# A change to a kernel

A Trainium2 kernel in raw Bass. Each change is traced through the code before it is run; then its result is given, and at the end why.

## The inputs

The reference program's inputs, by name, type and shape:

~~~text
L0_attn_x: float32 [8, 256, 128]
L0_attn_W_q: float32 [128, 128]
L0_attn_W_k: float32 [128, 128]
L0_attn_W_v: float32 [128, 128]
L0_attn_W_o: float32 [128, 128]
L0_ffn_gate_w: float32 [8, 128]
L0_ffn_shared_gate: float32 [256, 128]
L0_ffn_shared_up: float32 [256, 128]
L0_ffn_shared_down: float32 [128, 256]
L0_ffn_r_gate: float32 [8, 256, 128]
L0_ffn_r_up: float32 [8, 256, 128]
L0_ffn_r_down: float32 [8, 128, 256]
~~~

## The kernel

This version passes the check below. Parts that the changes do not touch are left out, as marked.

~~~python
from contextlib import ExitStack
import concourse.bass as bass
from concourse import mybir
from concourse.alu_op_type import AluOpType as ALU
import numpy as np
ACT = mybir.ActivationFunctionType
AX = mybir.AxisListType
F32 = mybir.dt.float32
BF16 = mybir.dt.bfloat16
I32 = mybir.dt.int32
U32 = mybir.dt.uint32
P = 128
D = 128
B, L = 8, 256
H, DH = 16, 8
F = 256
E = 8
N = B * L
TILES = N // P
CHUNK = 4
CHUNKS = TILES // CHUNK
SLOT_TILES = TILES + E - 1
FIRST = (4, 12)
STEP = [(slice(0, f), slice(f, TILES)) for f in FIRST]
BEFORE_RSTD = 3
HELD = 4
SURE = FIRST[1] - (E - 1)
LOADS = [(0, 2), (2, SURE), (SURE, 8), (8, 12), (12, 16), (16, 20), (20, SLOT_TILES)]
HOME = [f + E - 1 for f in FIRST]
PIECES = [(0, 2), (2, 4), (4, 8), (8, 12), (12, 14), (14, TILES)]
LOAD_OF = [k for k, (j0, j1) in enumerate(LOADS) for j in range(j0, j1)]
ROW = D + 1
EPS = 1e-5
KROWS = 64
MCOL = 6 * DH
QUADS = H // 4
def build(nc, x_in, wqkv_in, wo_in, wgate_in, shgu_in, shdn_in, rgu_in, rdn_in, tab_in, tabb_in, out):
    ctx = ExitStack()
    with ctx:
        def sb(name, shape, dt):
            return ctx.enter_context(nc.sbuf_tensor(name, shape, dt))
        def sem(name):
            return ctx.enter_context(nc.semaphore(name))
        def sems(name, n):
            return [sem(f"{name}{i}") for i in range(n)]
        x = sb("x", [P, TILES, D], F32)
        wqkv = sb("wqkv", [D, 3 * D], F32)
# ... lines 48 to 68 left out
        spare_no = tab[:, o + TILES:TAB_COLS]
        identb = tabb[:, 0:P]
        upper = tabb[:, P:2 * P]
        onesb = tabb[:, 2 * P:3 * P]
# ... lines 73 to 111 left out
        xs_dram = nc.dram_tensor("xs_sorted", (SLOT_TILES * P, ROW), F32, kind="Internal").ap()
        xs_slots = xs_dram.rearrange("(j p) d -> p j d", p=P)
        y_dram = nc.dram_tensor("y_by_token", (N + SLOT_TILES * P, D), F32, kind="Internal").ap()
# ... lines 115 to 122 left out
        rem = sb("rem", [P, 2, 2 * D], F32)
        parts = [sb(f"parts{u}", [P, 2, 2, 2, H // 2, KROWS], BF16) for u in range(2)]
        qkT = [sb(f"qkT{u}", [P, 2, 2, H // 4, L], BF16) for u in range(2)]
        vstage = sb("vstage", [P, 2, 2, D], F32)
        vx = [sb(f"vx{u}", [P, 2, H, 32], F32) for u in range(2)]
        negmax = sb("negmax", [P, 2, 2, H], F32)
        mrem = sb("mrem", [P, 2, H // 2], F32)
        probs = sb("probs", [P, 8, 2 * L], F32)
        pvs = sb("pvs", [P, 2, L], F32)
# ... lines 132 to 134 left out
        bank = [ctx.enter_context(nc.psum_tensor(f"bank{i}", [P, 512], F32)) for i in range(8)]
        work, sbank, stbank, pvbank = bank[0:2], bank[2:4], bank[4:7], bank[7]
        gate_bank, up_bank, down_bank, rank_bank = bank[4:6], bank[6:8], bank[1], bank[2]
        gT_bank, gu_bank, hT_bank, ry_bank = bank[4:6], bank[6:8], bank[3], bank[2]
        logits_bank = ((bank[3], bank[7]), (bank[3], bank[0]))
        rank = rank_bank[:, 0:(TILES + 1) * E]
        def logits_of(n, b):
            s = STEP[n][b]
            return logits_bank[n][b][:, 0:(s.stop - s.start) * E]
        def turned_bank(n, c):
            return bank[2 * n + c % 2]
        x_loaded = sems("x_loaded", CHUNKS)
        gate_loaded = sem("gate_loaded")
        tab_loaded, shw_loaded, rw_loaded, aw_loaded = (sem(n) for n in ("tab_loaded", "shw_loaded", "rw_loaded", "aw_loaded"))
        consts_set, buffers_cleared, slots_set, slots_cleared = (sem(n) for n in ("consts_set", "buffers_cleared", "slots_set", "slots_cleared"))
        ln_stats, ln_rstd, xn_ready = sem("ln_stats"), sem("ln_rstd"), sem("xn_ready")
        xT_filled, xT_copied = sem("xT_filled"), sem("xT_copied")
        lg_filled = sem("lg_filled")
        top_ready, tanh_ready, score_ready, onehot_ready = (sem(n) for n in ("top_ready", "tanh_ready", "score_ready", "onehot_ready"))
        rank_filled, slot_ready = sem("rank_filled"), sem("slot_ready")
        xs_ready, scattered = sems("xs_ready", 2), sems("scattered", 2)
        expert_ready = sem("expert_ready")
        sg_filled, su_filled, ssilu, sh_ready, sy_filled, sy_added = (sem(n) for n in ("sg_filled", "su_filled", "ssilu", "sh_ready", "sy_filled", "sy_added"))
        xg_loaded = sems("xg_loaded", len(LOADS))
        gT_filled, gT_copied, gu_filled, rsilu, rh_ready = (sem(n) for n in ("gT_filled", "gT_copied", "gu_filled", "rsilu", "rh_ready"))
        hT_filled, hT_copied, ry_filled, ys_ready = (sem(n) for n in ("hT_filled", "hT_copied", "ry_filled", "ys_ready"))
        y_scattered, y_loaded = sems("y_scattered", 2), sems("y_loaded", len(PIECES))
        ffn_added, out_stored = sem("ffn_added"), sem("out_stored")
        dve_step, pool_step = sem("dve_step"), sem("pool_step")
        uses = ["qkv0", "qkv1", "mb", "back", "oT", "wo", "ma", "xT"]
        lag = dict(qkv0=2, qkv1=2, back=-1, mb=0, oT=-1, wo=-1, ma=1, xT=3)
        filled = {n: sem("filled_" + n) for n in uses}
        emptied = {n: sem("emptied_" + n) for n in uses}
        a_stats, a_rstd, a_xn = sem("a_stats"), sem("a_rstd"), sem("a_xn")
        roped, rotated, part1, rem_ready, part2, part3, vx_ready = (sem(n) for n in ("roped", "rotated", "part1", "rem_ready", "part2", "part3", "vx_ready"))
        s_filled, s_reduced, m_split = sem("s_filled"), sem("s_reduced"), sem("m_split")
        qk_turned = [sems(f"qk_turned{half}", 2) for half in range(2)]
        st_filled, exp_done, pv_done, pv_copied = sem("st_filled"), sem("exp_done"), sem("pv_done"), sem("pv_copied")
        o_ready = sem("o_ready")
        class Steps:
            def __init__(self, eng, s):
                self.eng, self.s, self.n = eng, s, 0
            def note(self, ins):
                ins.then_inc(self.s, 1)
                self.n += 1
            def link(self, ins):
                ins.then_inc(self.s, 1)
                self.n += 1
                self.eng.wait_ge(self.s, self.n)
        HH = H // 2
        AHEAD = 5
        def part_at(u, t, q, rows):
            return parts[u][:, t, :, q, :, rows]
        def by_half(a_):
            return a_.rearrange("p (f h d) -> p f h d", f=2, d=DH)
        class Turn:
            def __init__(self, i):
                self.i, self.u, self.v = i, i % 2, 1 - i % 2
                has = lambda k: 0 <= i + k < B
                self.e, self.m, self.pr, self.nx, self.nx2, self.f = (has(k) for k in (0, 1, 2, 3, 4, -1))
            def unit(self, n):
                k = n + H - HH + AHEAD
                b, half, k = (self.i + k // H, k % H // HH, k % HH)
                return (b, half, k) if 0 <= b < B else None
            def early(self, late):
                c = self.i - late - (B - CHUNKS)
                return c if 0 <= c < CHUNKS - 1 else None
        def work_of(name):
            return work[uses.index(name) % 2]
        def st_bank(i, h):
            return (H * i + h) % 3
        def attention(turn):
            for i in range(-2, B + 1):
                turn(Turn(i))
        def routed(turn):
            for j in range(-1, SLOT_TILES + 1):
                turn(j, j % 2, lambda d, j=j: 0 <= j + d < SLOT_TILES)
        block = ctx.enter_context(nc.Block())
        @block.sync
        def _(sp):
            def turn_rows(b, half, t):
                u, s = b % 2, slice(t * P, (t + 1) * P)
                sp.wait_ge(part3, 2 * b + t + 1)
                if b >= 2:
                    sp.wait_ge(st_filled, H * (b - 2) + HH * (half + 1))
                sp.dma_start_transpose(
                    qkT[u][:, half, :, :, s].rearrange("p q r s -> p (q r) s"),
                    parts[u][:, t, half].rearrange("p q h c -> p (q h c)")).then_inc(qk_turned[half][u], 16)
            def attention_rows(batches):
                for b in batches:
                    for half in range(2):
                        for t in range(2):
                            turn_rows(b, half, t)
            xv = x_in.rearrange("p (c i d) -> c p i d", i=CHUNK, d=D)
            sp.dma_start(x[:, 0:CHUNK, :], xv[0]).then_inc(x_loaded[0], 16)
            sp.dma_start(tab[:], tab_in).then_inc(tab_loaded, 16)
            sp.dma_start(tabb[:], tabb_in).then_inc(tab_loaded, 16)
            sp.dma_start(wgate[:], wgate_in).then_inc(gate_loaded, 16)
            for c in range(1, CHUNKS):
                sp.dma_start(x[:, c * CHUNK:(c + 1) * CHUNK, :], xv[c]).then_inc(x_loaded[c], 16)
            sp.dma_start(shgu[:], shgu_in).then_inc(shw_loaded, 16)
            sp.dma_start(shdn[:], shdn_in).then_inc(shw_loaded, 16)
            sp.wait_ge(slots_set, 1)
            sp.dma_start(xs_slots, xg[:]).then_inc(slots_cleared, 16)
            sp.dma_start(rgu[:], rgu_in).then_inc(rw_loaded, 16)
            sp.dma_start(rdn[:], rdn_in).then_inc(rw_loaded, 16)
            sp.dma_start(wqkv[:], wqkv_in).then_inc(aw_loaded, 16)
            sp.dma_start(wo[:], wo_in).then_inc(aw_loaded, 16)
            for n in range(2):
                for k, (j0, j1) in enumerate(LOADS):
                    if k == 0:
                        sp.wait_ge(scattered[0], 16 * sum(FIRST[:n + 1]))
                    if j0 == (0, SURE)[n]:
                        sp.wait_ge(scattered[1], 16 * sum(TILES - f for f in FIRST[:n + 1]))
                    sp.dma_start(xg[:, j0:j1, :], xs_slots[:, j0:j1, :]).then_inc(xg_loaded[k], 16)
                if n == 0:
                    for k in range(len(LOADS)):
                        sp.wait_ge(xg_loaded[k], 16)
                    sp.dma_start(xs_slots[:, :, D:ROW].bitcast(I32), spare[:].unsqueeze(2), allow_slow_non_contiguous=True).then_inc(slots_cleared, 16)
                yv = y_dram[0:N, :].rearrange("(p i) d -> p i d", i=TILES)
                for k, (i0, i1) in enumerate(PIECES):
                    if i0 == 0:
# ... lines 257 to 270 left out
        def _(pool):
# ... lines 272 to 276 left out
            def ffn_rstd(n, c):
                pool.wait_ge(ln_stats, n * CHUNKS + c + 1)
                s = slice(c * CHUNK, (c + 1) * CHUNK)
                st.link(g.tensor_scalar_add(rstd[:, s], meanvar[:, s, 1], EPS))
                g.tensor_tensor(rstd[:, s], rstd[:, s], neghalf[:, s], ALU.pow).then_inc(ln_rstd, 1)
            def scatter(n, b, tiles):
                pool.wait_ge(slot_ready, 2 * n + b + 1)
                pool.wait_ge(slots_cleared, 16 * (n + 1))
                first = STEP[n][b].start
                done = sum(STEP[m][b].stop - STEP[m][b].start for m in range(n))
                for i in tiles:
                    pool.wait_ge(xs_ready[b], done + i - first + 1)
                    g.indirect_dma_start(
                        xs_dram, bass.IndirectOffsetOnAxis(ap=slot[:, i:i + 1], axis=0), xs[:, i, :], None,
                        bounds_check=SLOT_TILES * P - 1, oob_is_err=False).then_inc(scattered[b], 16)
            def scatter_results(n):
                for j in range(SLOT_TILES):
                    pool.wait_ge(xg_loaded[LOAD_OF[j]], 16 * (n + 1))
                    pool.wait_ge(ys_ready, n * SLOT_TILES + j + 1)
                    g.indirect_dma_start(
                        y_dram, bass.IndirectOffsetOnAxis(ap=xg[:, j, D:ROW].bitcast(U32), axis=0), ys[:, j, :], None,
                        bounds_check=N + SLOT_TILES * P - 1, oob_is_err=False).then_inc(y_scattered[int(j >= HOME[n])], 16)
                    if n == 0:
                        beside_routed(j)
# ... lines 301 to 308 left out
            for u in range(2):
# ... lines 310 to 312 left out
                for t in range(2):
                    g.memset(part_at(u, t, 1, slice(MCOL, MCOL + 3)), 1.0).then_inc(consts_set, 1)
            def turn(T, piece=None):
                i, u, v = T.i, T.u, T.v
                def split_max(b, half):
                    w, h0 = b % 2, half * HH
                    pool.wait_ge(s_reduced, H * b + HH * half + HH)
                    m = negmax[:, w, :, h0:h0 + HH]
                    mc = [parts[w][:, :, half, 0, :, MCOL + k] for k in range(3)]
                    st.link(g.tensor_copy(mc[0], m))
                    st.link(g.tensor_tensor(mrem[:], m, mc[0], ALU.subtract))
                    st.link(g.tensor_copy(mc[1], mrem[:]))
                    g.tensor_tensor(mc[2], mrem[:], mc[1], ALU.subtract).then_inc(m_split, 1)
                def clear_max_parts():
                    pool.wait_ge(filled["mb"], i + 1)
                    for t in range(2):
                        g.memset(part_at(u, t, 0, slice(MCOL, MCOL + 3)), 0.0)
                def rotate(t):
                    pool.wait_ge(roped, 2 * (i + 2) + t + 1)
                    g.tensor_tensor(rot[:, t, :], rc[:, t, :], rs[:, t, :], ALU.add).then_inc(rotated, 1)
                def remainder(t):
                    pool.wait_ge(part1, 2 * (i + 2) + t + 1)
                    for q in range(2):
                        cols = slice(q * D, (q + 1) * D)
                        ins = g.tensor_tensor(by_half(rem[:, t, cols]), by_half(rot[:, t, cols]), part_at(u, t, q, slice(2 * DH, 3 * DH)), ALU.subtract)
                    ins.then_inc(rem_ready, 1)
                def third(t):
                    pool.wait_ge(part2, 2 * (i + 2) + t + 1)
                    for q, at in ((0, 3), (1, 0)):
                        ins = g.tensor_tensor(
                            part_at(u, t, q, slice(at * DH, (at + 1) * DH)), by_half(rem[:, t, q * D:(q + 1) * D]),
                            part_at(u, t, q, slice(5 * DH, 6 * DH)), ALU.subtract)
                    ins.then_inc(part3, 1)
                def values(t):
                    vs = vstage[:, v, t, :].rearrange("p (f s g d) -> p f s g d", f=2, s=2, g=4)
                    vd = vx[v][:, t].rearrange("p (f s g) c -> p f s g c", f=2, s=2)
                    for k in range(2):
                        ins = g.tensor_copy(vd[:, :, k, :, k * DH:(k + 1) * DH], vs[:, :, k])
                    if t == 1:
                        ins.then_inc(vx_ready, 1)
                def inverse_std():
                    pool.wait_ge(a_stats, i + 4)
                    st.link(g.tensor_scalar_add(rstd2[:, v, :], meanvar2[:, v, :, 1], EPS))
                    g.tensor_tensor(rstd2[:, v, :], rstd2[:, v, :], neghalf[:, 0:2], ALU.pow).then_inc(a_rstd, 1)
                def normalise_rows(t):
                    pool.wait_ge(a_rstd, i + 4)
                    g.tensor_scalar(xn2[:, v, t, :], x[:, 2 * (i + 3) + t, :], meanvar2[:, v, t, 0:1], rstd2[:, v, t:t + 1],
                                    ALU.subtract, ALU.mult).then_inc(a_xn, 1)
                def spread_values():
                    pool.wait_ge(emptied["qkv1"], i + 2)
                    if i >= 1:
                        pool.wait_ge(pv_done, 4 * i)
                    values(0)
                    values(1)
                if piece == "deviation":
                    inverse_std()
                    return
                if i == -2:
                    return
                if i == -1:
                    rotate(0)
                    rotate(1)
                    remainder(0)
                    remainder(1)
                    third(0)
                    third(1)
                    spread_values()
                    split_max(0, 0)
                    inverse_std()
                    normalise_rows(0)
                    normalise_rows(1)
                    return
                if T.e:
                    split_max(i, 1)
                if T.pr:
                    rotate(0)
                    rotate(1)
                    clear_max_parts()
                if T.nx:
                    inverse_std()
                if T.pr:
                    remainder(0)
                if T.nx:
                    normalise_rows(0)
                if T.pr:
                    remainder(1)
                if T.nx:
                    normalise_rows(1)
                if T.pr:
                    third(0)
                if T.m:
                    split_max(i + 1, 0)
                if T.pr:
                    third(1)
                if T.m:
                    spread_values()
                if T.early(0) is not None:
                    ffn_rstd(1, T.early(0))
            def beside_routed(j):
                if j == 13:
                    turn(Turn(-3), "deviation")
                if j == 15:
                    turn(Turn(-2), "deviation")
# ... lines 416 to 423 left out
        def _(act):
            a = nc.scalar
            def copy_chunk(n, c):
                act.wait_ge(xT_filled, n * CHUNKS + c + 1)
                a.copy(xnT[:, c * 512:(c + 1) * 512], turned_bank(n, c)[:]).then_inc(xT_copied, 1)
            def tanh(n, b):
                act.wait_ge(top_ready, 2 * n + b + 1)
                a.activation(tanh_half[:, STEP[n][b]], top[:, STEP[n][b]], ACT.Tanh, scale=0.5).then_inc(tanh_ready, 1)
            def scale(n, b, tiles):
                act.wait_ge(score_ready, 2 * n + b + 1)
                for i in tiles:
                    a.activation(xs[:, i, 0:D], xn[:, i, :], ACT.Copy, scale=score[:, i:i + 1]).then_inc(xs_ready[b], 1)
            def silu(n, c):
                act.wait_ge(sg_filled, n * CHUNKS + c + 1)
                if n * CHUNKS + c:
                    act.wait_ge(sh_ready, n * CHUNKS + c)
                for k in range(2):
                    ins = a.activation(sgate[:, k, :], gate_bank[k][:], ACT.Silu)
                    ins.then_inc(ssilu, 1)
            def ffn(n):
# ... lines 444 to 465 left out
                def copy_gT(j):
                    act.wait_ge(gT_filled, r + j + 1)
                    a.copy(xgT[:, j % 2, :], gT_bank[j % 2][:, 0:P]).then_inc(gT_copied, 1)
                def turn(j, u, has):
                    if has(1):
                        act.wait_ge(gu_filled, r + j + 2)
                        if r + j + 1 >= 2:
                            act.wait_ge(rh_ready, r + j)
                        a.activation(rsg[:, 1 - u, :], gu_bank[1 - u][:, 0:F], ACT.Silu).then_inc(rsilu, 1)
                    if has(3):
                        copy_gT(j + 3)
                    if has(0):
                        act.wait_ge(hT_filled, r + j + 1)
                        if r + j >= 2:
                            act.wait_ge(ry_filled, r + j - 1)
                        a.copy(rhT[:, u, :, :].rearrange("p k s -> p (k s)"), hT_bank[:, 0:2 * P]).then_inc(hT_copied, 1)
                    if n == 0 and j >= 21 and j < 23:
                        attention_turn(Turn(-2), j - 21)
# ... lines 484 to 486 left out
            def attention_turn(T, piece=None):
                i, u, v = T.i, T.u, T.v
                def exponentials(h):
                    act.wait_ge(st_filled, 16 * i + h + 1)
                    if i >= 1 or h >= 8:
                        act.wait_ge(pv_done, 4 * i + (h // 4 - 1))
                    a.activation(probs[:, h % 8, :], stbank[st_bank(i, h)][:], ACT.Exp, scale=float(DH) ** -0.5).then_inc(exp_done, 1)
                def copy_queries(name):
                    w, seq, half = (u, i, 1) if name == "mb" else (v, i + 1, 0)
                    act.wait_ge(filled[name], seq + 1)
                    a.copy(qkT[w][:, half, 0].rearrange("p r s -> p (r s)"), work_of(name)[:].bitcast(BF16)).then_inc(emptied[name], 1)
                def part(t, rows, src, into, ready, done):
                    act.wait_ge(ready, 2 * (i + 2) + t + 1)
                    if ready is rotated and i >= 0:
                        act.wait_ge(filled["mb"], i + 1)
                    for q in range(2):
                        part_of = by_half(src[:, t, q * D:(q + 1) * D])
                        dst = part_at(u, t, q, slice(0, MCOL)).rearrange("p f h (s d) -> p f h s d", s=6)[:, :, :, into[q], :]
                        ins = a.copy(dst, part_of.unsqueeze(3).to_broadcast([P, 2, HH, rows, DH]))
                    ins.then_inc(done, 1)
                def copy_turned():
                    act.wait_ge(filled["xT"], i + 4)
                    a.copy(xnT2[:, v, :], work_of("xT")[:, 0:L]).then_inc(emptied["xT"], 1)
                first = lambda t: part(t, 3, rot, (slice(0, 6, 2), slice(1, 4)), rotated, part1)
                second = lambda t: part(t, 2, rem, (slice(1, 6, 4), slice(4, 6)), rem_ready, part2)
                if piece is not None:
                    first(piece)
                    return
                if i == -2:
                    second(0)
                    second(1)
                    copy_turned()
                    return
                for n in range(H):
                    if T.e:
                        exponentials(n)
                    if i == -1 and n == 10:
                        a.activation(table_use[:, 1:2], neghalf[:, 0:1], ACT.Exp)
                    if n == 2 and T.f:
                        act.wait_ge(pv_done, 4 * i)
                        a.copy(pvs[:].rearrange("p f s -> p (f s)"), pvbank[:]).then_inc(pv_copied, 1)
                    if i == B and n == 4:
                        silu(1, 0)
                    if n == 4 and T.pr:
                        first(0)
                    if n == 6 and T.pr:
                        first(1)
                    if n == 7 and T.pr:
                        second(0)
                    if n == (8 if i == -1 else 9) and T.pr:
                        second(1)
                    if n == 8 and T.f:
                        act.wait_ge(filled["oT"], i)
                        a.copy(oT[:], work_of("oT")[:, 0:L]).then_inc(emptied["oT"], 1)
                    if n == 12 and T.m:
                        copy_queries("ma")
                    if n == 14 and T.nx and i >= 0:
                        copy_turned()
                    if i == B - 1 and n == 11:
                        tanh(1, 0)
                    if i == B and n == 0:
                        a.activation(table_use[:, 2:3], neghalf[:, 0:1], ACT.Silu)
                        scale(1, 0, range(HELD))
            act.wait_ge(consts_set, 2)
            a.activation(table_use[:, 0:1], neghalf[:, 0:1], ACT.Silu)
            for u in range(2):
                a.copy(parts[u][:].bitcast(F32).rearrange("p t f q h c -> p (t f q h c)"), zero[:].to_broadcast([P, 2048])).then_inc(buffers_cleared, 1)
            ffn(0)
            attention(attention_turn)
            ffn(1)
        @block.vector
        def _(dve):
            v_ = nc.vector
            st = Steps(dve, dve_step)
            def normalise(o_, x_, mv, r_):
                return v_.tensor_scalar(o_, x_, mv, r_, ALU.subtract, ALU.mult)
            def moments(n, c):
                if n == 0:
                    dve.wait_ge(x_loaded[c], 16)
                else:
                    dve.wait_ge(emptied["wo"], 2 * c + 2)
                for i in range(c * CHUNK, (c + 1) * CHUNK):
                    ins = v_.bn_stats(stats[:, i, :], x[:, i, :])
                st.link(ins)
                for i in range(c * CHUNK, (c + 1) * CHUNK):
                    ins = v_.bn_aggr(meanvar[:, i, :], stats[:, i, :])
                ins.then_inc(ln_stats, 1)
            def normalise_chunk(n, c):
                dve.wait_ge(ln_rstd, n * CHUNKS + c + 1)
                for i in range(c * CHUNK, (c + 1) * CHUNK):
                    ins = normalise(xn[:, i, :], x[:, i, :], meanvar[:, i, 0:1], rstd[:, i:i + 1])
                    ins.then_inc(xn_ready, 1)
            def copy_chunk(n, c):
                dve.wait_ge(xT_filled, n * CHUNKS + c + 1)
                v_.tensor_copy(xnT[:, c * 512:(c + 1) * 512], turned_bank(n, c)[:]).then_inc(xT_copied, 1)
# ... lines 582 to 595 left out
            def weigh(n, b):
                s = STEP[n][b]
                dve.wait_ge(tanh_ready, 2 * n + b + 1)
                v_.tensor_scalar(score[:, s], tanh_half[:, s], 0.5, 0.5, ALU.mult, ALU.add).then_inc(score_ready, 1)
            def place(n, b):
# ... lines 601 to 622 left out
                lo = 1 + b
                st.note(v_.tensor_tensor(further[:], starts[:, lo + 1, :], starts[:, lo, :], ALU.subtract))
                st.link(v_.tensor_tensor(slot8[:, s, :], ranks[:, s, :], by_tile(starts[:, lo, :]), ALU.add))
                st.link(v_.tensor_tensor(past[:, s, :], slot8[:, s, :], by_tile(limit[:, lo, :]), ALU.is_ge))
# ... lines 627 to 631 left out
            def find_experts(n):
                st.link(v_.tensor_tensor(ended[:], flat_limit.unsqueeze(1).to_broadcast([1, SLOT_TILES, 3 * E]),
                                         tile_row[0:1, :].unsqueeze(2).to_broadcast([1, SLOT_TILES, 3 * E]), ALU.is_le))
                st.link(v_.tensor_reduce(expertf[:], ended[:], AX.X, ALU.add))
                st.link(v_.tensor_copy(expert[:], expertf[:]))
                v_.tensor_scalar(expert[:], expert[:], E - 1, None, ALU.bitwise_and).then_inc(expert_ready, 1)
            flat_limit = limit[0:1, 1:4, :].rearrange("p s e -> p (s e)")
            def shared_hidden(n, c):
                k0 = n * CHUNKS + c
                dve.wait_ge(ssilu, 2 * k0 + 2)
                if k0 >= 2:
                    dve.wait_ge(sy_filled, k0 - 1)
                for k in range(2):
                    dve.wait_ge(su_filled, 2 * k0 + k + 1)
                    ins = v_.tensor_tensor(sh[:, c % 2, k, :], sgate[:, k, :], up_bank[k][:], ALU.mult)
                ins.then_inc(sh_ready, 1)
            def ffn(n):
                def shared_add(c):
                    dve.wait_ge(sy_filled, n * CHUNKS + c + 1)
                    s = slice(c * CHUNK, (c + 1) * CHUNK)
                    xc = x[:, s, :].rearrange("p i d -> p (i d)")
                    v_.scalar_tensor_tensor(out=xc, in0=down_bank[:], scalar=0.5, in1=xc, op0=ALU.mult, op1=ALU.add).then_inc(sy_added, 1)
# ... lines 654 to 685 left out
                def turn(j, u, has):
                    if has(1):
                        dve.wait_ge(rsilu, r + j + 2)
                        if r + j >= 1:
                            dve.wait_ge(hT_filled, r + j)
                        v_.tensor_tensor(rh[:, 1 - u, :], rsg[:, 1 - u, :], gu_bank[1 - u][:, F:2 * F], ALU.mult).then_inc(rh_ready, 1)
                    if has(-1):
                        dve.wait_ge(ry_filled, r + j)
                        v_.tensor_copy(ys[:, j - 1, :], ry_bank[:, 0:D]).then_inc(ys_ready, 1)
                    if n == 0:
                        beside_routed(j)
# ... lines 697 to 700 left out
            def add_experts(n, k):
                i0, i1 = PIECES[k]
                if i0 == 0:
                    dve.wait_ge(sy_added, CHUNKS * (n + 1))
                dve.wait_ge(y_loaded[k], 16 * (n + 1))
                v_.scalar_tensor_tensor(out=x[:, i0:i1, :], in0=yg[:, i0:i1, :], scalar=0.5, in1=x[:, i0:i1, :],
                                        op0=ALU.mult, op1=ALU.add).then_inc(ffn_added, i1 - i0)
            def turn(T, piece=None):
                i, u, v = T.i, T.u, T.v
                def copy_queries(name):
                    w, seq, half = (u, i, 1) if name == "mb" else (v, i + 1, 0)
                    dve.wait_ge(filled[name], seq + 1)
                    v_.tensor_copy(qkT[w][:, half, 0].rearrange("p r s -> p (r s)"), work_of(name)[:].bitcast(BF16)).then_inc(emptied[name], 1)
                def maxima(b, half, k):
                    w, h0 = b % 2, half * HH
                    dve.wait_ge(s_filled, H * b + HH * half + k + 1)
                    v_.tensor_reduce(negmax[:, w, :, h0 + k], sbank[(h0 + k) % 2][:].rearrange("p (t s) -> p t s", t=2),
                                     AX.X, ALU.max, negate=True).then_inc(s_reduced, 1)
                def rope(t):
                    name = f"qkv{t}"
                    dve.wait_ge(filled[name], i + 3)
                    if i >= -1:
                        dve.wait_ge(rotated, 2 * (i + 1) + t + 1)
                    bk = work_of(name)
                    qk = bk[:, 0:2 * D]
                    heads = lambda a_: a_.rearrange("p (h d) -> p h d", d=DH)
                    pairs = lambda a_: a_.rearrange("p (h r two) -> p h r two", r=DH // 2, two=2)
                    sn = sin[:, t, :].rearrange("p (r two) -> p r two", two=2)
                    v_.tensor_tensor(heads(rc[:, t, :]), heads(qk), cos[:, t, :].unsqueeze(1).to_broadcast([P, 2 * H, DH]), ALU.mult)
                    for odd in range(2):
                        ins = v_.tensor_tensor(pairs(rs[:, t, :])[:, :, :, odd], pairs(qk)[:, :, :, 1 - odd],
                                               sn[:, :, odd].unsqueeze(1).to_broadcast([P, 2 * H, DH // 2]), ALU.mult)
                    ins.then_inc(roped, 1)
                    if i >= 0:
                        dve.wait_ge(vx_ready, i + 1)
                    v_.tensor_copy(vstage[:, u, t, :], bk[:, 2 * D:3 * D]).then_inc(emptied[name], 1)
                def tile(t, w=1):
                    return x[:, bass.ds(t, w), :].rearrange("p a d -> p (a d)")
                def moments_of(k, w):
                    dve.wait_ge(ffn_added, 2 * (i + k) + 2)
                    for t in range(2):
                        ins = v_.bn_stats(stats2[:, t, :], tile(2 * (i + k) + t))
                    st.link(ins)
                    for t in range(2):
                        ins = v_.bn_aggr(meanvar2[:, w, t, :], stats2[:, t, :])
                    ins.then_inc(a_stats, 1)
# ... lines 747 to 757 left out
                def normalise_batch():
                    dve.wait_ge(a_rstd, i + 4)
                    for t in range(2):
                        ins = normalise(xn2[:, v, t, :], tile(2 * (i + 3) + t), meanvar2[:, v, t, 0:1], rstd2[:, v, t:t + 1])
                        ins.then_inc(a_xn, 1)
                def add_attention():
                    dve.wait_ge(filled["wo"], i)
                    v_.tensor_tensor(tile(2 * (i - 1), 2), work_of("wo")[:, 0:L], tile(2 * (i - 1), 2), ALU.add).then_inc(emptied["wo"], 1)
                def copy_turned():
                    dve.wait_ge(filled["xT"], i + 4)
                    v_.tensor_copy(xnT2[:, v, :], work_of("xT")[:, 0:L]).then_inc(emptied["xT"], 1)
                if piece == "rows":
                    add_experts(0, i + 3)
                    moments_of(3, v)
# ... lines 772 to 778 left out
                def rotate(t):
                    dve.wait_ge(roped, t + 1)
                    v_.tensor_tensor(rot[:, t, :], rc[:, t, :], rs[:, t, :], ALU.add).then_inc(rotated, 1)
                def remainder(t):
                    dve.wait_ge(part1, t + 1)
                    for q in range(2):
                        cols = slice(q * D, (q + 1) * D)
                        ins = v_.tensor_tensor(by_half(rem[:, t, cols]), by_half(rot[:, t, cols]), part_at(u, t, q, slice(2 * DH, 3 * DH)), ALU.subtract)
                    ins.then_inc(rem_ready, 1)
                def third(t):
                    dve.wait_ge(part2, t + 1)
                    for q, at in ((0, 3), (1, 0)):
                        ins = v_.tensor_tensor(
                            part_at(u, t, q, slice(at * DH, (at + 1) * DH)), by_half(rem[:, t, q * D:(q + 1) * D]),
                            part_at(u, t, q, slice(5 * DH, 6 * DH)), ALU.subtract)
                    ins.then_inc(part3, 1)
                if piece == "rope":
                    rope(0)
                    return
                if piece == "rotate":
                    rotate(0)
                    rope(1)
                    return
                if piece == "rotate on":
                    rotate(1)
                    return
                if piece == "remainder":
                    remainder(0)
                    return
                if i == -2:
                    remainder(1)
                    third(0)
                    third(1)
                    return
                if i == -1:
                    rope(0)
                    rope(1)
                for n in range(H):
                    if T.unit(n):
                        maxima(*T.unit(n))
                    if i == 0 and n == 9:
                        add_experts(0, 3)
                    if n == 13 and 0 <= i <= 1:
                        add_experts(0, i + 4)
                    if n == (4 if i == B - 1 else 10) and T.early(1) is not None:
                        normalise_chunk(1, T.early(1))
                    if i == B - 1 and n == 4:
                        copy_chunk(1, 0)
                        copy_chunk(1, 1)
                    if i == B - 1 and n == 6:
                        copy_chunk(1, 2)
                    if i == B - 1 and n == 9:
                        choose(1, 0)
                    if i == B - 1 and n == 13:
                        weigh(1, 0)
                        place(1, 0)
                    if n == 15 and T.early(0) is not None:
                        moments(1, T.early(0))
                    if i == -1 and n == 10:
                        add_experts(0, 2)
                        moments_of(3, v)
                    if n == 2 and T.pr and i >= 0:
                        rope(0)
                    if n == 4 and T.pr and i >= 0:
                        rope(1)
                    if n == (4 if i == B else 7) and T.f:
                        divide()
                    if i == B and n == 5:
                        shared_hidden(1, 0)
                    if n == 5 and T.e:
                        copy_queries("mb")
                    if n == 12 and T.f:
                        add_attention()
                    if n == 15 and i == -1:
                        copy_turned()
                    if n == 15 and T.nx2:
                        moments_of(4, u)
            def beside_routed(j):
                if j == 15:
                    turn(Turn(-3), "rows")
                if j == 16:
                    turn(Turn(-2), "rows")
                if j == 17:
                    turn(Turn(-3), "normalise")
                if j == 18:
                    turn(Turn(-3), "turned")
                if j == 19:
                    turn(Turn(-2), "rope")
                if j == 20:
                    turn(Turn(-2), "rotate")
                if j == 21:
# ... lines 870 to 884 left out
        def _(pe):
            t_ = nc.tensor
            def mm(o_, l, r, start=True, stop=True, **k):
                return t_.matmul(o_, l, r, start=start, stop=stop, **k)
            def turn_chunk(n, c):
                pe.wait_ge(xn_ready, (n * CHUNKS + c + 1) * CHUNK)
                if c >= 2:
                    pe.wait_ge(xT_copied, n * CHUNKS + c - 1)
                for i in range(CHUNK):
                    ins = t_.transpose(turned_bank(n, c)[:, i * P:(i + 1) * P], xn[:, c * CHUNK + i, :], ident)
                ins.then_inc(xT_filled, 1)
            def logits(n, c):
                if n == 0 and c == 0:
                    pe.wait_ge(gate_loaded, 16)
                pe.wait_ge(xT_copied, n * CHUNKS + c + 1 + (n == 1 and c == 0))
                b = int(c * CHUNK >= FIRST[n])
                for i in range(c * CHUNK, (c + 1) * CHUNK):
                    at = (i - STEP[n][b].start) * E
                    ins = mm(logits_of(n, b)[:, at:at + E], xnT[:, i * P:(i + 1) * P], wgate[:])
                if (c + 1) * CHUNK == STEP[n][b].stop:
                    ins.then_inc(lg_filled, 1)
# ... lines 906 to 917 left out
            def shared_gate(n, c, halves=range(2)):
                k0 = n * CHUNKS + c
                if k0:
                    pe.wait_ge(ssilu, 2 * k0)
                for k in halves:
                    ins = mm(gate_bank[k][:], shgu[:, k * P:(k + 1) * P], xnT[:, c * 512:(c + 1) * 512])
                if k:
                    ins.then_inc(sg_filled, 1)
            def shared_up(n, c):
                k0 = n * CHUNKS + c
                if k0:
                    pe.wait_ge(sh_ready, k0)
                for k in range(2):
                    mm(up_bank[k][:], shgu[:, F + k * P:F + (k + 1) * P], xnT[:, c * 512:(c + 1) * 512]).then_inc(su_filled, 1)
            def shared_down(n, c):
                k0 = n * CHUNKS + c
                pe.wait_ge(sh_ready, k0 + 1)
                if k0:
                    pe.wait_ge(sy_added, k0)
                for i in range(CHUNK):
                    for k in range(2):
                        ins = mm(down_bank[:, i * P:(i + 1) * P], sh[:, c % 2, k, i * P:(i + 1) * P], shdn[:, k, :],
                                 start=(k == 0), stop=(k == 1))
                ins.then_inc(sy_filled, 1)
            def ffn(n):
# ... lines 943 to 979 left out
                pe.load(expert_regs, expert[0:1, :])
                experts = [t_.snap(r_, min_val=0, max_val=E - 1) for r_ in expert_regs]
                shared_down(n, 3)
                r = n * SLOT_TILES
                if n == 0:
                    pe.wait_ge(rw_loaded, 32)
                def turn_g(j):
                    if j < 2 or LOAD_OF[j] != LOAD_OF[j - 1]:
                        pe.wait_ge(xg_loaded[LOAD_OF[j]], 16 * (n + 1))
                    if r + j >= 2:
                        pe.wait_ge(gT_copied, r + j - 1)
                    t_.transpose(gT_bank[j % 2][:, 0:P], xg[:, j, 0:D], ident).then_inc(gT_filled, 1)
                def turn(j, u, has):
                    if has(1):
# ... lines 994 to 999 left out
                    if has(0):
# ... lines 1001 to 1003 left out
                        for k in range(2):
                            ins = t_.transpose(hT_bank[:, k * P:(k + 1) * P], rh[:, u, k * P:(k + 1) * P], ident)
                        ins.then_inc(hT_filled, 1)
                    if has(-1):
# ... lines 1008 to 1011 left out
                        for k in range(2):
                            ins = mm(ry_bank[:, 0:D], rhT[:, v, k, :], rdn[:, bass.ds(experts[j - 1] * (2 * D) + k * D, D)], start=(k == 0), stop=(k == 1))
                        ins.then_inc(ry_filled, 1)
                    if n == 0 and j == 18:
                        pe.wait_ge(sy_added, CHUNKS)
                        attention_turn(Turn(-3), "rows")
                    if n == 0 and j == 19:
                        pe.wait_ge(aw_loaded, 32)
                        attention_turn(Turn(-2), "project")
                turn_g(0)
                turn_g(1)
                routed(turn)
            def attention_turn(T, piece=None):
                i, u, v = T.i, T.u, T.v
                def work_bank(name):
                    at = uses.index(name)
                    for back in range(2, 3 * len(uses), 2):
                        before_ = uses[(at - back) % len(uses)]
                        seq = i - (back - at + len(uses) - 1) // len(uses) + lag[before_]
                        if 0 <= seq < B:
                            pe.wait_ge(emptied[before_], seq + 1)
                            break
                    return work_of(name)
                def turn_parts(name):
                    w, half = (u, 1) if name == "mb" else (v, 0)
                    to = work_bank(name)[:].bitcast(BF16)
                    for pair in range(4):
                        for t in range(2):
                            at = (2 * pair + t) * P
                            ins = t_.transpose(to[:, at:at + P], parts[w][:, t, half, 0, 2 * pair:2 * pair + 2, :].rearrange("p a c -> p (a c)"), identb)
                    ins.then_inc(filled[name], 1)
                def scores(b, half, k):
                    at = H * b + HH * half + k
                    if k == 0:
                        pe.wait_ge(qk_turned[half][b % 2], 32 * (b // 2 + 1))
                    if at >= 2:
                        pe.wait_ge(s_reduced, at - 1)
                def score_part(b, half, k, t):
                    rows, at = slice(k % 2 * KROWS, (k % 2 + 1) * KROWS), H * b + HH * half + k
                    ins = mm(sbank[at % 2][:, t * L:(t + 1) * L], qkT[b % 2][rows, half, 0, k // 2, t * P:(t + 1) * P], qkT[b % 2][rows, half, 1, k // 2, :])
                    if t:
                        ins.then_inc(s_filled, 1)
                def scores_t(h):
                    if h % HH == 0:
                        pe.wait_ge(emptied[("ma", "mb")[h // HH]], i + 1)
                    if H * i + h >= 3:
                        pe.wait_ge(exp_done, H * i + h - 2)
                def score_t_part(h, k):
                    rows, half, r = slice(h % 2 * KROWS, (h % 2 + 1) * KROWS), h // HH, h % HH // 2
                    ins = mm(stbank[st_bank(i, h)][:, k * L:(k + 1) * L], qkT[u][rows, half, 1, r, k * P:(k + 1) * P], qkT[u][rows, half, 0, r, :])
                    if k:
                        ins.then_inc(st_filled, 1)
                def values(b, k):
                    if k == 0:
                        pe.wait_ge(vx_ready, b + 1)
                        if b >= 1:
                            pe.wait_ge(pv_copied, b)
                    pe.wait_ge(exp_done, H * b + 4 * k + 4)
                    f_, s2 = k // 2, k % 2
                    for c in range(2):
                        for g in range(4):
                            h = 4 * k + g
                            ins = mm(pvbank[32 * g:32 * g + 32, f_ * L:(f_ + 1) * L], vx[b % 2][:, c, h, :],
                                     probs[:, h % 8, c * L:(c + 1) * L], start=(s2 == 0 and c == 0), stop=(s2 == 1 and c == 1))
                    ins.then_inc(pv_done, 1)
                def unread(n):
                    if n < 7:
                        to = work[1]
                        pe.wait_ge(emptied["wo"], i - 1)
                    elif n < 10:
                        to = bank[2]
                        pe.wait_ge(xT_copied, CHUNKS + 3)
                    else:
                        to = work[0]
                        pe.wait_ge(emptied["oT"], i)
                    mm(to[:, 0:TABB_COLS], onesb, tabb[:])
                def project(t):
                    w = work_bank(f"qkv{t}")
                    if t == 0:
                        pe.wait_ge(emptied["xT"], i + 3)
                    mm(w[:, 0:3 * D], xnT2[:, u, t * P:(t + 1) * P], wqkv[:]).then_inc(filled[f"qkv{t}"], 1)
                def turn_back():
                    w = work_bank("back")
                    pe.wait_ge(pv_copied, i)
                    for c in range(4):
                        ins = t_.transpose(w[:, c * P:(c + 1) * P], pvs[:, c % 2, (c // 2) * P:(c // 2 + 1) * P], ident)
                    ins.then_inc(filled["back"], 1)
                def turn_out():
                    w = work_bank("oT")
                    pe.wait_ge(emptied["back"], i)
                    for t in range(2):
                        ins = t_.transpose(w[:, t * P:(t + 1) * P], oatt[:, t, :], ident)
                    ins.then_inc(filled["oT"], 1)
                def project_out():
                    w = work_bank("wo")
                    pe.wait_ge(emptied["oT"], i)
                    for t in range(2):
                        ins = mm(w[:, t * P:(t + 1) * P], oT[:, t * P:(t + 1) * P], wo[:])
                    ins.then_inc(filled["wo"], 1)
                def turn_normalised():
                    w = work_bank("xT")
                    pe.wait_ge(a_xn, 2 * (i + 3) + 2)
                    for t in range(2):
                        ins = t_.transpose(w[:, t * P:(t + 1) * P], xn2[:, v, t, :], ident)
                    ins.then_inc(filled["xT"], 1)
                if piece == "rows":
                    turn_normalised()
                    return
                if piece == "project":
                    project(0)
                    project(1)
                    return
                if i == -2:
                    turn_normalised()
                    return
                if i == -1:
                    project(0)
                    project(1)
                for n in range(H):
                    unit = T.unit(n)
                    if unit:
                        scores(*unit)
                        score_part(*unit, 0)
                    if T.e:
                        scores_t(n)
                        score_t_part(n, 0)
                    if unit:
                        score_part(*unit, 1)
                    if T.e:
                        score_t_part(n, 1)
                    if i == B - 1 and n == 4:
                        for c in range(2):
                            pe.wait_ge(s_reduced, H * B)
                            turn_chunk(1, c)
                    if i == B - 1 and n == 6:
                        turn_chunk(1, 2)
                    if i == B - 1 and n in (7, 8, 9):
                        logits(1, n - 7)
                    if i == B - 1 and n == 13:
                        count(1, 0)
                    if i == B and n == 4:
                        pe.wait_ge(exp_done, H * B)
                        shared_gate(1, 0)
                    if i == B and n == 6:
                        pe.wait_ge(pv_copied, B)
                        shared_up(1, 0)
                    if n == 2 and T.f:
                        values(i - 1, 3)
                    if n in (1, 3) and T.pr and i >= 0:
                        project(n // 2)
                    if n == 5 and T.e:
                        pe.wait_ge(m_split, 2 * i + 2)
                        turn_parts("mb")
                    if n in (6, 10, 14) and T.e:
# ... lines 1166 to 1174 left out
                    if n == 13 and T.m:
                        pe.wait_ge(m_split, 2 * (i + 1) + 1)
                        turn_parts("ma")
                    if n == 15 and T.nx:
# ... lines 1179 to 1185 left out
TAB_COLS = P + 4 * DH + 4 * E + 2 * E * E + E + SLOT_TILES + TILES + SLOT_TILES
TABB_COLS = 3 * P
def tables():
# ... lines 1189 to 1194 left out
    row = lambda a: np.tile(np.asarray(a, f).reshape(1, -1), (P, 1))
# ... lines 1196 to 1201 left out
def kernel(L0_attn_x, L0_attn_W_q, L0_attn_W_k, L0_attn_W_v, L0_attn_W_o, L0_ffn_gate_w, L0_ffn_shared_gate,
# ... lines 1203 to 1223 left out
    aps = [nc.dram_tensor("in_" + k, v.shape, mybir.dt.from_np(v.dtype), kind="ExternalInput").ap() for k, v in arrays.items()]
    out = nc.dram_tensor("out_x", (P, TILES * D), F32, kind="ExternalOutput").ap()
# ... lines 1226 to 1229 left out
~~~

## The check

Each version is built for the chip and then run in the instruction-level simulator with its race detector on. The run must end, and the outputs must be finite and agree with the reference within bounds. A version can fail by a data race, a semaphore race, a deadlock, NaN or inf, wrong values, a read of memory that it has not written, or a refusal by the build. The simulator fills memory that was never written with NaN and refuses most reads of bytes that still belong to an earlier tile. The race detector takes semaphore waits and drains, with what follows from them, as order. Queue order serves between TensorE's matmuls and transposes, except in the row-tile case below; on another engine it does not order a compute instruction's write after an earlier compute instruction's read, whatever the distance. It also counts as data races, when nothing orders them, two engines on one PSUM bank and 32-partition quadrant, reads included; two matmuls from different row tiles of one tiling mode into one bank and quadrant; and two Pool instructions in which different Q7 cores both read or both write the same 16 partitions, the cores being counted from each operand's start partition. A wait on an engine's compute instruction covers its earlier compute instructions. Most reads of SBUF or PSUM bytes last written under another tensor's name are refused, padding included.

## Change 1, to the kernel above

~~~diff
--- before.py
+++ after.py
@@ -171,6 +171,7 @@
         qk_turned = [sems(f"qk_turned{half}", 2) for half in range(2)]
         st_filled, exp_done, pv_done, pv_copied = sem("st_filled"), sem("exp_done"), sem("pv_done"), sem("pv_copied")
         o_ready = sem("o_ready")
+        first_turned, first_by_act, first_by_dve = (sem(n) for n in ("first_turned", "first_by_act", "first_by_dve"))
         class Steps:
             def __init__(self, eng, s):
                 self.eng, self.s, self.n = eng, s, 0
@@ -199,6 +200,9 @@
             def early(self, late):
                 c = self.i - late - (B - CHUNKS)
                 return c if 0 <= c < CHUNKS - 1 else None
+        def first_turns(t, q):
+            rows = qkT[0][:, 0, q, :, t * P:(t + 1) * P]
+            return rows, stbank[t][:].bitcast(BF16)[:, q * 512:(q + 1) * 512].rearrange("p (r s) -> p r s", r=4)
         def work_of(name):
             return work[uses.index(name) % 2]
         def st_bank(i, h):
@@ -222,7 +226,7 @@
                     parts[u][:, t, half].rearrange("p q h c -> p (q h c)")).then_inc(qk_turned[half][u], 16)
             def attention_rows(batches):
                 for b in batches:
-                    for half in range(2):
+                    for half in range(int(b == 0), 2):
                         for t in range(2):
                             turn_rows(b, half, t)
             xv = x_in.rearrange("p (c i d) -> c p i d", i=CHUNK, d=D)
@@ -377,7 +381,6 @@
                     third(0)
                     third(1)
                     spread_values()
-                    split_max(0, 0)
                     inverse_std()
                     normalise_rows(0)
                     normalise_rows(1)
@@ -516,6 +519,11 @@
                     second(0)
                     second(1)
                     copy_turned()
+                    for t in range(2):
+                        act.wait_ge(first_turned, t + 1)
+                        for q in range(2 - t):
+                            to, src = first_turns(t, q)
+                            a.copy(to, src).then_inc(first_by_act, 1)
                     return
                 for n in range(H):
                     if T.e:
@@ -810,8 +818,19 @@
                     third(0)
                     third(1)
                     return
+                def split_first():
+                    dve.wait_ge(s_reduced, HH)
+                    m = negmax[:, 0, :, 0:HH]
+                    mc = [parts[0][:, :, 0, 0, :, MCOL + k] for k in range(3)]
+                    st.link(v_.tensor_copy(mc[0], m))
+                    st.link(v_.tensor_tensor(mrem[:], m, mc[0], ALU.subtract))
+                    st.link(v_.tensor_copy(mc[1], mrem[:]))
+                    v_.tensor_tensor(mc[2], mrem[:], mc[1], ALU.subtract).then_inc(m_split, 1)
                 if i == -1:
                     rope(0)
+                    dve.wait_ge(first_turned, 2)
+                    to, src = first_turns(1, 1)
+                    v_.tensor_copy(to, src).then_inc(first_by_dve, 1)
                     rope(1)
                 for n in range(H):
                     if T.unit(n):
@@ -835,6 +854,7 @@
                     if n == 15 and T.early(0) is not None:
                         moments(1, T.early(0))
                     if i == -1 and n == 10:
+                        split_first()
                         add_experts(0, 2)
                         moments_of(3, v)
                     if n == 2 and T.pr and i >= 0:
@@ -1040,10 +1060,21 @@
                             at = (2 * pair + t) * P
                             ins = t_.transpose(to[:, at:at + P], parts[w][:, t, half, 0, 2 * pair:2 * pair + 2, :].rearrange("p a c -> p (a c)"), identb)
                     ins.then_inc(filled[name], 1)
+                def turn_first(t):
+                    pe.wait_ge(part3, t + 1)
+                    to = stbank[t][:].bitcast(BF16)
+                    for q in range(2):
+                        for pair in range(4):
+                            at = (4 * q + pair) * P
+                            ins = t_.transpose(to[:, at:at + P], parts[0][:, t, 0, q, 2 * pair:2 * pair + 2, :].rearrange("p a c -> p (a c)"), identb)
+                    ins.then_inc(first_turned, 1)
                 def scores(b, half, k):
                     at = H * b + HH * half + k
-                    if k == 0:
-                        pe.wait_ge(qk_turned[half][b % 2], 32 * (b // 2 + 1))
+                    if at == 0:
+                        pe.wait_ge(first_by_act, 3)
+                        pe.wait_ge(first_by_dve, 1)
+                    elif k == 0:
+                        pe.wait_ge(qk_turned[half][b % 2], 32 * (b // 2 + (half or b % 2)))
                     if at >= 2:
                         pe.wait_ge(s_reduced, at - 1)
                 def score_part(b, half, k, t):
@@ -1125,7 +1156,9 @@
                     turn_normalised()
                     return
                 if i == -1:
+                    turn_first(0)
                     project(0)
+                    turn_first(1)
                     project(1)
                 for n in range(H):
                     unit = T.unit(n)
~~~

### Trace

1. Hunks in order.
- Hunk 1: three new semaphores, `first_turned`, `first_by_act`, `first_by_dve`.
- Hunk 2: `first_turns(t, q)` pairs `qkT[0][:, 0, q, :, t*P:(t+1)*P]` with bf16 columns `q*512:(q+1)*512` of `stbank[t]` (bank 4 for t=0, bank 5 for t=1).
- Hunk 3: SP skips the two DMA transposes of b=0, half 0; `qk_turned[0][0]` loses 32.
- Hunk 4: Pool drops `split_max(0, 0)` at i=-1, with its wait `s_reduced >= 4` and one `m_split` increment.
- Hunk 5: ACT at i=-2 copies (t,q) = (0,0), (0,1), (1,0) out of banks 4 and 5.
- Hunk 6: DVE gains `split_first` (`negmax`, `mrem`, `parts[0]`, `m_split`) and, at i=-1, the copy of (1,1) out of bank 5.
- Hunk 7: `split_first()` is called at i=-1, n=10.
- Hunk 8: PE gains `turn_first(t)`, eight transposes into `stbank[t]`; `scores` gets new waits.
- Hunk 9: PE calls `turn_first(0)`, `project(0)`, `turn_first(1)`, `project(1)` at i=-1.

2. Shapes and operands. A bank is 512 fp32, so 1024 bf16 columns. `at = (4 * q + pair) * P` runs 0, 128, ..., 896, ending at 1024. The source `parts[0][:, t, 0, q, 2*pair:2*pair+2, :]` is 2 × 64 = 128 bf16 columns, against the bf16 identity `identb`. Every output run starts on a 4-byte boundary, has unit step and even length, the form in which the Trainium skill's page "PSUM — Partial Sum Buffer" says a 2-byte transpose lands each element at its own address. The copies read PSUM as bf16 on ACT and DVE and write SBUF, shape [128, 4, 128] on both sides (`H // 4` = 4). The operands are legal.

3. Layout. Pair r of q lands at bf16 column q*512 + r*128, which `rearrange("p (r s) -> p r s", r=4)` maps to `qkT[0][:, 0, q, r, t*P + s]`. Rows 0-63 hold head 2r, rows 64-127 head 2r+1, and `score_part` reads `rows = k % 2 * KROWS`, `r = k // 2`. The four copies (0,0), (0,1), (1,0), (1,1) cover both q and both t, so half 0 of `qkT[0]` is written whole under its own name.

4. Writers of `parts[0]` before `turn_first`. `pe.wait_ge(part3, t + 1)` is met by DVE's `third(0)` and `third(1)` at i=-2, the value the removed DMA waited for (`2 * b + t + 1`, b=0). Can Pool's `third` at i=-1 supply those counts? It waits `part2 >= 3`, behind `rem_ready >= 3`, `part1 >= 3`, `rotated >= 3` and `roped >= 3`; `roped` 3 is DVE's `rope(0)` at i=-1, which is queued after both DVE `third` calls and whose increment covers them. The counts 1 and 2 are unambiguous.

5. Is bank 4 or 5 free when `turn_first` writes? Both are also `gT_bank`, read by ACT's `copy_gT`. The last is `copy_gT(22)` in routed turn j=19. ACT's `first(0)` comes later, at j=21, and `part3` follows from `part1` through `rem_ready` and `part2`, so the wait on `part3` covers those copies. `gate_bank` use in `ffn(0)` precedes them on ACT too. Parts of `ffn` are left out.

6. ACT's reads. t=0: `act.wait_ge(first_turned, 1)`, then two copies from bank 4, `first_by_act` = 1, 2. PE meanwhile writes bank 0 (`project(0)`) and bank 5, other banks. t=1: `act.wait_ge(first_turned, 2)`, `range(2 - 1)` gives q=0 only, a read of bank 5, bf16 columns 0-511, all 128 partitions; `first_by_act` = 3.

7. DVE's read. At i=-1: `rope(0)`, `dve.wait_ge(first_turned, 2)`, then `tensor_copy` of `first_turns(1, 1)`: bank 5, bf16 columns 512-1023, all 128 partitions. This is the bank ACT reads in step 6, in all four quadrants. Both engines are released by the same increment, the last transpose of `turn_first(1)`.

8. Does anything place ACT's (1,0) copy before DVE's (1,1) copy? DVE never waits on `first_by_act`. Its waits ahead of the copy are those of `rope(0)` at i=-1: `filled["qkv0"] >= 2` and `rotated >= 1`; `vx_ready` applies only for i >= 0. `filled["qkv0"]` 2 is PE's `project(0)`, which waits `emptied["xT"] >= 2`, ACT's `copy_turned()` at i=-2. That instruction stands before the new loop on ACT, so it covers none of the three copies. PE's wait `first_by_act >= 3` is in `scores` at `at == 0`, after `turn_first(1)`, and so is not carried by `first_turned`.

9. Does anything place DVE's copy before ACT's? ACT never waits on `first_by_dve`. Its waits before (1,0) are `rem_ready`, `filled["xT"] >= 2` and `first_turned`, all met by instructions that precede DVE's copy or do not depend on it. Neither direction is ordered. The same PSUM page states that two engines on one bank and quadrant collide, a ScalarE read with a VectorE read included, even at disjoint columns; the check counts this as a data race.

10. Is the pair reached, or does a cycle stop the run first? PE at i=-1: `turn_first(0)` needs `part3 >= 1`; `project(0)` needs `emptied["xT"] >= 2` from ACT before its new waits, and `work_bank("qkv0")` resolves to `oT` with seq -3, skipped, then `mb` seq -2, then `qkv0` seq 0, emptied by `rope(0)` at i=-2; `turn_first(1)` needs `part3 >= 2` from DVE at i=-2. None depends on `first_by_*`. Both copies are issued.

11. `qk_turned` counts. Half 0, u=0: b=2 waits 32 × (1 + 0) = 32, b=4 waits 64, b=6 waits 96; SP adds 32 for each of b=2, 4, 6. Half 0, u=1: b=1 waits 32 × (0 + 1) = 32, b=7 waits 128. Half 1: b=0 waits 32, b=7 waits 128. All agree with SP's increments.

12. Reuse of banks 4 and 5. `score_t_part` first writes them at i=0 (`st_bank(0, 0)` = 0, `st_bank(0, 1)` = 1), after PE's waits `first_by_act >= 3` and `first_by_dve >= 1` at i=-1. `unit(n)` at i=-1 has k = n + 13, so (0,0,0) falls at n=3. Those waits also guard the first read of `qkT[0]`.

13. `split_first`. With `HH = H // 2` = 8, the wait is `s_reduced >= 8`, which corrects the 4 written in step 1 for the removed Pool wait: `H*0 + 0 + HH` = 8. The `maxima` for k=0..7 run at n=3..10, and at n=10 `maxima` precedes `split_first`, so the count is met. It writes columns 48-50 of `parts[0]`, half 0, q=0, which `turn_first` read; `s_reduced` follows `s_filled`, on PE after those transposes. `m_split` 1 comes from DVE; Pool's `split_max(0, 1)` waits `s_reduced >= 16`, from DVE `maxima` at i=0, queued after `split_first`, which orders both `m_split` 2 and Pool's write of `mrem`.

14. Weighing. Shapes, counts, layout and the moved split close. The pair in steps 6 to 9, ACT and DVE both reading bank 5 after `first_turned >= 2` with no wait between them, is unordered on every schedule and is reached in turn i=-1. The check is expected to stop there with a PSUM bank conflict, reported as a data race.

Verdict before the run: it fails with a data race (chance of passing: 4 in 100).

### Result

The version failed with a data race.

~~~text
PsumBankConflict: PSUM bank conflict (core 0): Activation READ(bank5) and the earlier DVE READ(bank5) both use PSUM bank 5, partitions 0-31, and nothing orders them: the earlier instruction is DVE instruction #194 and engine Activation is only synchronized with DVE instructions through #189.
Prior Instruction I-2337 : DVE TensorCopy wait:S[first_turned]>=2 out=[dt.bfloat16@qkT0_set+1152:[[4096, 128], [256, 4], [1, 128]]] in=[dt.bfloat16@bank5_set+512:[[1024, 128], [1, 512]]]  update:S[first_by_dve]++1
Current Instruction I-1225 : ACT TensorCopy wait:S[first_turned]>=2 out=[dt.bfloat16@qkT0_set+128:[[4096, 128], [256, 4], [1, 128]]] in=[dt.bfloat16@bank5_set:[[1024, 128], [1, 512]]]  update:S[first_by_act]++1
~~~

## Trying a fix

Steps 6 to 9 found it: the (1,0) Activation copy and the (1,1) DVE copy both read bank5 after `first_turned` 2. DVE #194 lies beyond #189, the last one Activation is synchronized with. DVE must wait for `first_by_act` 3; Activation keeps its order.

~~~diff
--- before.py
+++ after.py
@@ -830,4 +830,5 @@
                     rope(0)
                     dve.wait_ge(first_turned, 2)
+                    dve.wait_ge(first_by_act, 3)
                     to, src = first_turns(1, 1)
                     v_.tensor_copy(to, src).then_inc(first_by_dve, 1)
~~~

Count 3 of `first_by_act` is Activation's only read of bank5, so DVE's read then follows it. No cycle appears: at i=-2 Activation needs `part3` 1 and 2 through PE, queued on DVE before this wait, and `project(0)` needs only `copy_turned()`. The moved split is ordered by `s_filled` and `s_reduced`. The remaining risk is a second conflict, hidden so far, in left-out lines or in the split. Chance of passing: 90 in 100.

The patched version passed the check.

The run confirms that `first_by_act` 3 before DVE's copy cures the fault; the patched version was not run on a chip. Given up: the two reads' overlap, and `rope(1)` waits too. "DVE must wait" is too strong: ACT could wait for `first_by_dve`. "Activation's only read of bank5" holds for these copies alone; `exponentials` reads it too. "`project(0)` needs only `copy_turned()`" is false: it also needs `emptied["qkv0"]` 1, from `rope(0)` at i=-2.

## Why change 1 failed

The rule is the check's, and the Trainium skill's page "PSUM — Partial Sum Buffer" agrees: two engines on one bank and quadrant collide, read against read and at disjoint columns too. Before the change, SP's DMA transposes filled this half of `qkT[0]` from `parts[0]`, with no PSUM read at all.

A chip would be harmed when the two copies overlap: by that page, `PSUM_COLLISION`, status 1004 and mostly wrong data read (not run here).

The trace in hindsight. Steps 7 to 9 decided it: same bank, same releasing increment, no wait either way.

Step 1 was false: "its wait `s_reduced >= 4`"; `H * b + HH * half + HH` is 0 + 0 + 8 = 8, as step 13 corrected.

Step 10 was false: "resolves to `oT` with seq -3, skipped, then `mb` seq -2, then `qkv0` seq 0". At i=-1 the walk is `ma` seq -1, `oT` seq -3, `mb` seq -2, then `qkv0` seq 0; the resulting wait stands.

Step 5 rested partly on left-out `ffn` lines, step 4 on left-out `beside_routed` calls. The patched version keeps those lines, so the simulator accepts them.

To carry over. When the evacuation of a PSUM result is split between ScalarE and VectorE, work out the bank and the quadrants of each share: disjoint columns do not keep two readers of one bank and quadrant apart. Put the shares in different banks or different quadrants, or order the two reads.
